# A change to a kernel

A Trainium2 kernel in raw Bass. Each change is traced through the code before it is run; then its result is given, and at the end why.

## The inputs

From the reference program:

~~~python
kernel_name = 'mk_decoder_postln_d1_seqx_r4_3ec612'
~~~

The reference program's inputs, by name, type and shape:

~~~text
x: float32 [8, 256, 256]
ctx_1024: float32 [8, 256, 256]
L0_attn_w_qkv: float32 [256, 768]
L0_attn_b_qkv: float32 [768]
L0_attn_w_proj: float32 [256, 256]
L0_attn_b_proj: float32 [256]
L0_xattn_Wq: float32 [256, 256]
L0_xattn_Wk: float32 [256, 256]
L0_xattn_Wv: float32 [256, 256]
L0_xattn_gru_wih: float32 [768, 256]
L0_xattn_gru_whh: float32 [768, 256]
L0_xattn_gru_bih: float32 [768]
L0_xattn_gru_bhh: float32 [768]
L0_xattn_slot_norm_w: float32 [256]
L0_xattn_input_norm_w: float32 [256]
L0_ffn_expert_sel: float32 [16, 256]
L0_ffn_keys: float32 [16, 256, 64]
L0_ffn_values: float32 [16, 64, 256]
L0_ffn_route_scale: float32 [1]
~~~

## The kernel

This version passes the check below. Parts that the changes do not touch are left out, as marked.

~~~python
from contextlib import ExitStack
import concourse.bass as bass
from concourse import mybir
F32, F32R, BF16 = mybir.dt.float32, mybir.dt.float32r, mybir.dt.bfloat16
ALU = mybir.AluOpType
ACT = mybir.ActivationFunctionType
AX = mybir.AxisListType
B, T, D = 8, 256, 256
P = 128
H, DH = 16, 16
NT = T // P
NC = D // P
G3 = 3 * D
NE, EH, TOPK = 16, 64, 4
NH = NE * EH // P
ITERS = 3
PAIRS = B // 2
LN_EPS, RMS_EPS = 1e-5, 1e-6
MASKED = -1e30
HI, LO = 0, 1
PASSES = ((HI, HI), (HI, LO), (LO, HI))
HI_FIRST = ((HI, HI), (LO, HI), (HI, LO))
UNITS = 2 * ITERS
QUADS = 4 * B
LEAD = 4
TAIL = 8
HIDDEN = 6
K_ROWS = 2 * 3 * DH
CROSS_LINKS = UNITS * 2 + 2 * 2
EXPERT_LINKS = 2 * 11
EXPERT_LINKS_BEFORE = 9
def due(per, i, k, back=0, step=1):
    return (i * per + (1 - back) * per + k) * step
def pair_of(quad, c):
    return 2 * (quad % 4) + c
def after(engine, signal, count):
    if count > 0:
        engine.wait_ge(signal, count)
def decoder_layer(nc, x, xT, ctx, w_qkv, w_proj, wq, wk, wv, wihT, whhT, eselT, keys, values, cols, lines, out):
    stack = ExitStack()
    with stack:
        def sb(name, shape, dt=F32, where=stack):
            return where.enter_context(nc.sbuf_tensor(name, shape, dt))
        def sem(name):
            return stack.enter_context(nc.semaphore(name))
        events = []
        passed = sem("passed")
        def event(name, per, step=1):
            events.append((sem(name), per * step))
            return events[-1][0]
# ... lines 51 to 136 left out
        q_rows = nc.dram_tensor("q_rows", (B, 8, 48, NC * T), F32, kind="Internal").ap()
        k_rows = nc.dram_tensor("k_rows", (B, 8, 48, NC * T), F32, kind="Internal").ap()
# ... lines 139 to 147 left out
        logT = sb("logT", [NE, 2, T])
        x2T_hl = sb("x2T_hl", [P, 2, 2, NC, T], F32R)
        sv = ExitStack()
        spread32 = sb("spread32", [P, NH, P], where=sv)
        sv.close()
        values_hl = sb("values_hl", [P, 2, NH, D], F32R)
        x2 = sb("x2", [P, B * NT, D])
        keys_hl = sb("keys_hl", [P, 2, NC, NE * EH], F32R)
        prb = sb("prb", [P, NT, 24])
        prbx = sb("prbx", [P, NT, 24])
        top8 = sb("top8", [P, NT, 8])
        gate = sb("gate", [P, NT, NE])
        gsum = sb("gsum", [P, NT])
        ginv = sb("ginv", [P, NT])
        gateT_hl = sb("gateT_hl", [P, 2, T], F32R)
        spread = sb("spread", [P, NH, P], F32R)
        st = ExitStack()
        st_ihT = sb("st_ihT", [P, NC, G3], where=st)
        st.close()
        s2 = ExitStack()
        hidden = sb("hidden", [P, NC, T], where=s2)
        s_max = sb("s_max", [P, 2, NT], where=s2)
        s_sum = sb("s_sum", [P, 2, NT], where=s2)
        s_inv = sb("s_inv", [P, 2, NT], where=s2)
        tot = sb("tot", [P, T], where=s2)
        inv_tot = sb("inv_tot", [P, T], where=s2)
        cand = sb("cand", [P, NC, T], where=s2)
        diff = sb("diff", [P, NC, T], where=s2)
        stats2 = sb("stats2", [P, 2 * NT, 6], where=s2)
        mv2 = sb("mv2", [P, 2 * NT, 2], where=s2)
        std2 = sb("std2", [P, 2, 2, NT], where=s2)
        s2.close()
        bank = [stack.enter_context(nc.psum_tensor(f"bank{n}", [P, 512], F32)) for n in range(8)]
        def halves(b):
            return bank[b][:, :].rearrange("p (a n) -> p a n", a=2)
        w_in = [sem(f"w_in{n}") for n in range(9)]
        consts = sem("consts")
        prep_mm = sem("prep_mm")
        prep_act = sem("prep_act")
        prep_pool = sem("prep_pool")
        prep_dve = sem("prep_dve")
        ffn_in, ffn_hi, ffn_lo = sem("ffn_in"), sem("ffn_hi"), sem("ffn_lo")
        x_arr = [sem(f"x_arr{j}") for j in range(2)]
        xT_arr, xT_hi, xT_lo = sem("xT_arr"), sem("xT_hi"), sem("xT_lo")
        xr_ok = sem("xr_ok")
        q_mm, q_hi, q_lo = sem("q_mm"), sem("q_hi"), sem("q_lo")
        k_mm, k_hi, k_lo = sem("k_mm"), sem("k_hi"), sem("k_lo")
        v_mm, v_ok = sem("v_mm"), sem("v_ok")
        xT_first = [sem(f"xT_first{b}") for b in range(2)]
        spot_in, spot_ok = sem("spot_in"), sem("spot_ok")
        set_mm, set_q, set_k = sem("set_mm"), sem("set_q"), sem("set_k")
        rows_out = [sem(f"rows_out{b}") for b in range(2)]
        ops_in = [[sem(f"ops_in{b}{h}") for h in range(2)] for b in range(2)]
        n_mm, max_ok = sem("n_mm"), sem("max_ok")
        neg_mm, neg_ok = sem("neg_mm"), sem("neg_ok")
        neg_in = [sem(f"neg_in{h}") for h in range(2)]
        t_mm, exp_ok, sel_ok, pv_mm = sem("t_mm"), sem("exp_ok"), sem("sel_ok"), sem("pv_mm")
        a_ok, yT_mm, inv_ok, yn_ok = sem("a_ok"), sem("yT_mm"), sem("inv_ok"), sem("yn_ok")
        y_mm, y_hi, y_lo = sem("y_mm"), sem("y_hi"), sem("y_lo")
        pr_mm, u1_ok = sem("pr_mm"), sem("u1_ok")
        ln1, var1, rstd1, x1_ok = sem("ln1"), sem("var1"), sem("rstd1"), sem("x1_ok")
        x1T_mm, x1T_ok = sem("x1T_mm"), sem("x1T_ok")
        c_arr = [event(f"c_arr{j}", 1, 16) for j in range(2)]
        c_sq, c_mean, c_rstd, c_kept = event("c_sq", 2), event("c_mean", 2), event("c_rstd", 2), event("c_kept", 1)
        cT_mm, cT_hi, cT_lo = event("cT_mm", 2), event("cT_hi", 2), event("cT_lo", 2)
        kT_mm, kT_hi, kT_lo = event("kT_mm", 2), event("kT_hi", 2), event("kT_lo", 2)
        vg_mm, vg_hi, vg_lo = event("vg_mm", 6), event("vg_hi", 6), event("vg_lo", 6)
        sl_ok, sl_hi, sl_lo = event("sl_ok", UNITS), event("sl_hi", UNITS), event("sl_lo", UNITS)
        sq_ok, sq_sum = event("sq_ok", UNITS), event("sq_sum", UNITS)
        ss_mm, ms_ok, rs_ok = event("ss_mm", UNITS), event("ms_ok", UNITS), event("rs_ok", UNITS)
        rb_mm, rb_ok = event("rb_mm", UNITS), event("rb_ok", UNITS)
        sc_mm, sc_ok = event("sc_mm", UNITS), event("sc_ok", UNITS)
        smax_ok, e_ok, z_ok = event("smax_ok", UNITS), event("e_ok", UNITS), event("z_ok", UNITS)
        si_ok, sh_ok = event("si_ok", UNITS), event("sh_ok", UNITS)
        tt_mm, tt_ok, it_ok = event("tt_mm", UNITS), event("tt_ok", UNITS), event("it_ok", UNITS)
        at_ok, at_hi, at_lo = event("at_ok", UNITS), event("at_hi", UNITS), event("at_lo", UNITS)
        r_mm, z_mm, hn_mm, xn_mm = (event(n, UNITS) for n in ("r_mm", "z_mm", "hn_mm", "xn_mm"))
        r_ok, zt_ok, g_ok, np_ok, n_ok, hb_ok = (event(n, UNITS) for n in ("r_ok", "zt_ok", "g_ok", "np_ok", "n_ok", "hb_ok"))
        uu_ok, uT_mm = event("uu_ok", 2), event("uT_mm", 2)
        var2, rstd2, x2_ok = event("var2", 2), event("rstd2", 2), event("x2_ok", 2)
        xf_ok = event("xf_ok", 2)
        tT_mm, tT_hi, tT_lo = event("tT_mm", 2), event("tT_hi", 2), event("tT_lo", 2)
        lg_mm, lg_ok, lT_mm, lx_ok = event("lg_mm", 2), event("lg_ok", 2), event("lT_mm", 2), event("lx_ok", 2)
        gt_ok, gT_mm, gT_hi, gT_lo = event("gt_ok", 2), event("gT_mm", 2), event("gT_hi", 2), event("gT_lo", 2)
        h_mm, h_relu, gb_mm = event("h_mm", 8), event("h_relu", 8), event("gb_mm", 8)
        h_ok, h_hi, h_lo = event("h_ok", 8), event("h_hi", 8), event("h_lo", 8)
        o_mm, u3_ok = event("o_mm", 2), event("u3_ok", 2)
        var3, rstd3, y_ok = event("var3", 2), event("rstd3", 2), event("y_ok", 2)
        stored = [event(f"stored{j}", 1, 16) for j in range(2)]
        cross_chain, expert_chain, last_chain = sem("cross_chain"), sem("expert_chain"), sem("last_chain")
        links = [0]
        def next_link():
            links[0] += 1
            return links[0]
        BESIDE = {(0, 0): [("neg", 4, 1), ("k", 2, 2)], (0, 1): [("k", 2, 3)], (1, 1): [("yT", 2, -1)],
                  (2, 0): [("neg", 4, 2), ("v", 2, 2)], (2, 1): [("y", 2, -1)],
                  (3, 0): [("x1T", 2, -2)], (3, 1): [("pr", 2, -1)],
                  (4, 0): [("neg", 4, 3), ("v", 2, 3)], (5, 1): [("yT", 2, 0)],
                  (6, 0): [("neg", 4, 4), ("q", 2, 4)], (6, 1): [("y", 2, 0)],
                  (7, 0): [("x1T", 2, -1), ("q", 2, 5)], (7, 1): [("pr", 2, 0)]}
        BOUNDS = {"neg": (0, 16), "k": (2, 8), "q": (2, 8), "v": (2, 8), "yT": (0, 8), "y": (0, 8), "pr": (0, 8), "x1T": (0, 8)}
        QUADS_AND_TAIL = range(-LEAD, QUADS + TAIL)
        FIRST_BESIDE = {(-4, 0): [("v", 0), ("v", 1)], (-1, 2): [("w", 0)], (0, 2): [("w", 1)], (1, 0): [("w", 2)],
                        (1, 2): [("w", 3)], (2, 2): [("w", 4)]}
        def beside(quad, third):
            period, place = divmod(quad, 8)
            work = list(FIRST_BESIDE.get((quad, third), ()))
            for name, per, first in BESIDE.get((place, third), ()):
                low, high = BOUNDS[name]
                if low <= per * period + first < high:
                    work.append((name, per * period + first))
            return work
        W_READ = (12, 13, 14, 15, 16)
        BESIDE_BANK, BESIDE_FREE = {}, {}
        turn, freed = 0, {6: None, 7: None}
        for quad in QUADS_AND_TAIL:
            for third in range(3):
                for name, n in beside(quad, third):
                    turn += turn % 2 == 0 and (name, n) == ("x1T", B - 1)
                    for part in range(2 if name == "yT" else 1):
                        b = 6 + turn % 2
                        BESIDE_BANK[name, n, part], BESIDE_FREE[name, n, part] = b, freed[b]
                        freed[b] = {"neg": (neg_ok, n + 1), "k": (k_lo, n + 1), "q": (q_lo, n + 1), "v": (v_ok, n + 1), "w": (prep_dve, W_READ[n] if name == "w" else 0),
                                    "yT": (yn_ok, 2 * n + part + 1), "y": (y_lo, n + 1), "pr": (u1_ok, n + 1),
                                    "x1T": (x1T_ok, n + 1)}[name]
                        turn += 1
        VALUE_BLOCKS = [(c, blocks) for c in range(NC) for blocks in (slice(0, 4 * P), slice(4 * P, G3))]
        def set_bank(s, use):
            return 2 + (3 * s + use) % 4
        def context(j):
            cT, kT, *vg = ((0, 1, 3, 2, 0), (1, 0, 3, 6, 7))[j]
            jobs = [(("cT", j), cT, cT_lo, 2, 2 + j + 1), (("kT", j), kT, kT_lo, 2, 2 + j + 1)]
            return jobs + [(("vg", 3 * j + g), vg[g], vg_lo, 6, 6 + 3 * j + g + 1) for g in range(3)]
        def front(u):
            return [(("ss", u), MEANS_BANK[u], ms_ok, UNITS, u + 1), (("sc", u), 3, sc_ok, UNITS, u + 1), (("rb", u), 1, rb_ok, UNITS, u + 1)]
        def mid(u):
            return [(("tt", u), 2, tt_ok, UNITS, u + 1), (("r", u), 4, r_ok, UNITS, u + 1), (("z", u), 5, zt_ok, UNITS, u + 1),
                    (("hn", u), 6, hb_ok, UNITS, u + 1)]
        def back(u):
            return [(("xn", u), 7, np_ok, UNITS, u + 1)]
        MEANS_BANK = [0] * (UNITS + 1) + [1]
        jobs2 = []
        for u in range(UNITS):
            jobs2 += (front(u + 1) if 0 < u < UNITS - 1 else front(u + 1)[1:]) + back(u)
            jobs2 += context(0)[:1] if u == 4 else []
            jobs2 += mid(u + 1) if u + 1 < UNITS else []
            jobs2 += front(UNITS)[:1] + context(0)[1:] + context(1)[:1] if u == 4 else []
        jobs2 += context(1)[1:2] + mid(UNITS)[:1] + context(1)[2:] + [(("uT", 0), 2, x2_ok, 2, 1)] + front(UNITS + 1)[:1]
        jobs2 += mid(UNITS)[1:] + [(("uT", 1), 0, x2_ok, 2, 2)]
        BANK2 = {job[0]: job[1] for job in jobs2}
        FIRST_BANK = {("cT", 0): (0, max_ok, 3 * QUADS), ("kT", 0): (1, max_ok, 3 * QUADS),
                      ("vg", 0): (0, cT_lo, due(2, -1, 3)), ("vg", 1): (1, kT_lo, due(2, -1, 3)),
                      ("vg", 2): (0, vg_lo, due(6, -1, 7)), ("cT", 1): (1, vg_lo, due(6, -1, 8)),
                      ("kT", 1): (0, vg_lo, due(6, -1, 9)), ("vg", 3): (1, cT_lo, due(2, -1, 4)),
                      ("vg", 4): (1, vg_lo, due(6, -1, 10)), ("vg", 5): (0, kT_lo, due(2, -1, 4)),
                      ("ss", UNITS): (2, exp_ok, 3 * QUADS), ("sc", UNITS): (3, exp_ok, 3 * QUADS),
                      ("rb", UNITS): (2, ms_ok, due(UNITS, -1, UNITS + 1)),
                      ("ss", UNITS + 1): (2, rb_ok, due(UNITS, -1, UNITS + 1)), ("tt", UNITS): (2, ms_ok, due(UNITS, -1, UNITS + 2)),
                      ("r", UNITS): (4, a_ok, 2 * B - 1), ("z", UNITS): (5, a_ok, 2 * B), ("hn", UNITS): (6, x1T_ok, B - 1)}
        def context_bank(key, first):
            return FIRST_BANK[key][0] if first else BANK2[key]
        EXPERT_ORDER = [("gb", 0), ("gb", 1), ("gT", 1), ("h", 4), ("gb", 2), ("h", 5), ("gb", 3), ("tT", 0),
                        ("h", 6), ("gb", 4), ("h", 7), ("gb", 5), ("tT", 1), ("gb", 6), ("lg", 0), ("gb", 7),
                        ("half", 0), ("lT", 0), ("o", 0), ("lg", 1), ("half", 1), ("gT", 0), ("o", 1), ("lT", 1),
                        ("h", 0), ("h", 1), ("h", 2), ("h", 3)]
        FIRST_ORDER = [("gb", 0), ("gb", 1), ("h", 4), ("h", 5), ("gb", 2), ("h", 6), ("gb", 3), ("gT", 1), ("h", 7), ("gb", 4), ("tT", 0)] + EXPERT_ORDER[11:]
        AHEAD = (("tT", 0), ("tT", 1), ("lg", 0), ("lT", 0), ("lg", 1), ("gT", 0), ("lT", 1), ("h", 0), ("h", 1), ("h", 2), ("h", 3))
        FIRST_TEXT = (1, 3)
        LAST_TEXT = (0, 2)
        jobs3 = []
        for name, n in EXPERT_ORDER:
            b, signal, per = {"tT": (n, tT_lo, 2), "lg": (n, lg_ok, 2), "lT": (n, lx_ok, 2), "gT": (n, gT_lo, 2),
                              "h": (4 + n % 2, h_relu, 8), "gb": (6 + n % 2, h_ok, 8), "half": (2 + n, u3_ok, 2), "o": (2 + n, u3_ok, 2)}[name]
            jobs3.append(((name, n), b, signal, per, n + 1 + (per if (name, n) in AHEAD else 0)))
        def bank_free(jobs, i, key, final=False):
            at = [job[0] for job in jobs].index(key)
            b = jobs[at][1]
            before = [job for job in jobs[:at] if job[1] == b and not (final and job[4] > job[3])]
            last = [job for job in jobs if job[1] == b][-1]
            _, _, signal, per, k = before[-1] if before else last
            return b, signal, due(per, i, k, back=0 if before else 1)
        def split3(pe, dst, left, right, first, last):
            for n, (a, b) in enumerate(PASSES):
                mm = pe.matmul(dst, left(a), right(b), start=first and n == 0, stop=last and n == 2,
                               skip_group_check=True)
            return mm
        def transpose4(pe, b, src):
            for c in range(2):
                for t in range(2):
                    mm = pe.transpose(halves(b)[:, c, t * P:(t + 1) * P], src(t, c), ident[:, :])
            return mm
        VG_ROWS = (((0, 2, 0),), ((0, 1, 0), (1, 1, 1)), ((0, 2, 1),))
        def f32(ap):
            return ap.bitcast(F32)
        block = stack.enter_context(nc.Block())
        @block.sync
        def _(sp):
            def rows(w, n):
                return w.rearrange("(c p) n -> p c n", p=P)
            def load_x(n):
                after(sp, u1_ok, n - 1)
                sp.dma_start(x_in[:, n % 2, :, :], x[n, :, :].rearrange("(t p) d -> p t d", p=P)).then_inc(x_arr[n % 2], 16)
            def load_xT(pair):
                after(sp, xT_lo, 2 * pair)
                sp.dma_start(xT_in[:, :, :], rows(xT[pair, :, :], NC)).then_inc(xT_arr, 16)
            def rows_of(mem, n):
                return mem[n, :, :, :].rearrange("s (a d) w -> s d a w", a=3)
            def write_q(pair, b):
                sp.wait_ge(q_lo, 2 * pair + 2)
                dst = rows_of(q_rows, 2 * pair + b)
                hi = f32(q_hl[:, HI, b, :, :]).rearrange("p c t -> p (c t)")
                for part in range(2):
                    sp.dma_start(dst[:, :, part, :], hi).then_inc(rows_out[b], 16)
                sp.dma_start(dst[:, :, 2, :], f32(q_hl[:, LO, b, :, :]).rearrange("p c t -> p (c t)")).then_inc(rows_out[b], 16)
            def write_k(pair, b):
                sp.wait_ge(k_lo, 2 * pair + 2)
                dst = rows_of(k_rows, 2 * pair + b)
                hi = f32(k_hl[:, HI, b, :, :]).rearrange("p c t -> p (c t)")
                for part in range(0, 3, 2):
                    sp.dma_start(dst[:, :, part, :], hi).then_inc(rows_out[b], 16)
                sp.dma_start(dst[:, :, 1, :], f32(k_hl[:, LO, b, :, :]).rearrange("p c t -> p (c t)")).then_inc(rows_out[b], 16)
            def operands(n, half):
                sp.wait_ge(rows_out[n % 2], 16 * 6 * ((n + 1) // 2))
                after(sp, t_mm, 3 * (4 * (n - 2) + 2 * half + 2))
                pairs = slice(4 * half, 4 * half + 4)
                for e in range(2):
                    sp.dma_start(f32(q_op[48 * e:48 * e + 48, n % 2, e, pairs, :]).rearrange("p q t -> p (q t)"),
                                 q_rows[n, :, :, :].rearrange("(s e) r w -> e r s w", e=2)[e, :, 2 * half:2 * half + 2, :]
                                 ).then_inc(ops_in[n % 2][half], 16)
                sp.dma_start(f32(k_op[0:K_ROWS, n % 2, pairs, :]).rearrange("p q t -> p (q t)"),
                             k_rows[n, :, :, :].rearrange("(s e) r w -> (e r) s w", e=2)[:, 2 * half:2 * half + 2, :]
                             ).then_inc(ops_in[n % 2][half], 16)
            def maxima(hh):
                n, half = hh // 2, hh % 2
                sp.wait_ge(neg_ok, hh + 1)
                for e in range(2):
                    sp.dma_start(f32(q_op[K_ROWS:K_ROWS + 1, n % 2, e, 4 * half:4 * half + 4, :]),
                                 f32(negT[4 * e:4 * e + 4, hh % 2, :])).then_inc(neg_in[hh % 2], 16)
            sp.dma_start(cols_sb[:, :], cols).then_inc(w_in[0], 16)
            sp.dma_start(st_qkv[:, 0, :, :], rows(w_qkv[0, :, :], NC)).then_inc(w_in[1], 16)
            sp.dma_start(xT_in[:, :, 0:T], rows(xT[0, :, :], NC)[:, :, 0:T]).then_inc(xT_first[0], 16)
            sp.dma_start(st_qkv[:, 1, :, :], rows(w_qkv[1, :, :], NC)).then_inc(w_in[2], 16)
            sp.dma_start(xT_in[:, :, T:], rows(xT[0, :, :], NC)[:, :, T:]).then_inc(xT_first[1], 16)
            sp.dma_start(st_qkv[:, 2, :, :], rows(w_qkv[2, :, :], NC)).then_inc(w_in[3], 16)
            sp.dma_start(st_wk[:, :, :], rows(wk, NC)).then_inc(w_in[5], 16)
            sp.dma_start(st_wq[:, :, :], rows(wq, NC)).then_inc(w_in[5], 16)
            sp.dma_start(lines_sb[:, :, :], lines.rearrange("p (a n) -> p a n", a=2)).then_inc(w_in[4], 16)
            sp.dma_start(st_wv[:, :, :], rows(wv, NC)).then_inc(w_in[6], 16)
            sp.dma_start(st_ihT[:, :, :], rows(wihT, NC)).then_inc(w_in[6], 16)
            sp.dma_start(st_hhT[:, :, :], rows(whhT, NC)).then_inc(w_in[7], 16)
            sp.dma_start(st_proj[:, :, :], rows(w_proj, NC)).then_inc(w_in[8], 16)
            sp.dma_start(st_esel[:, :, :], rows(eselT, NC)).then_inc(w_in[8], 16)
            load_xT(1)
            write_q(0, 1)
            write_k(0, 1)
            load_x(0)
            load_x(1)
            for quad in QUADS_AND_TAIL:
                period, place = divmod(quad, 8)
                if 0 <= quad < QUADS - 8:
                    for signal, count in events[quad::QUADS - 8]:
                        sp.sem_inc(signal, count)
                if quad == QUADS - 10:
                    for j in range(2):
                        sp.dma_start(c_in[:, j, :, :], ctx[j, :, :].rearrange("(t p) d -> p t d", p=P)).then_inc(c_arr[j], 16)
                if place == 0:
                    if 1 <= 2 * period + 1 < B:
                        operands(2 * period + 1, 1)
                    if 1 <= period + 1 < PAIRS:
                        write_q(period + 1, 0)
                    if 2 <= 2 * period < B:
                        load_x(2 * period)
                elif place == 1 and 1 <= period + 1 < PAIRS:
                    write_k(period + 1, 0)
                elif place == 2 and 2 <= 2 * period + 2 < B:
                    operands(2 * period + 2, 0)
                    write_q(period + 1, 1)
                elif place == 3 and 1 <= period + 1 < PAIRS:
                    write_k(period + 1, 1)
                elif place == 4:
                    if 2 <= 2 * period + 2 < B:
                        operands(2 * period + 2, 1)
                    if 2 <= 2 * period + 1 < B:
                        load_x(2 * period + 1)
                elif place == 6:
                    if 1 <= 2 * period + 3 < B:
                        after(sp, consts, 14 if period == -1 else 0)
                        operands(2 * period + 3, 0)
                    if 2 <= period + 3 < PAIRS:
                        load_xT(period + 3)
                if quad % 2 == 0 and 0 <= quad // 2 + 1 < 2 * B:
                    maxima(quad // 2 + 1)
            sp.wait_ge(x1T_ok, B)
            def load_context(i):
                for j in range(2):
                    sp.wait_ge(cT_mm, due(2, i, j + 1, back=1))
                    sp.sem_inc(passed, 1)
                    sp.wait_ge(c_sq, due(2, i, j + 1, back=1))
                    sp.sem_inc(passed, 1)
                    sp.dma_start(c_in[:, j, :, :], ctx[i * 2 + j, :, :].rearrange("(t p) d -> p t d", p=P)).then_inc(c_arr[j], 16)
            sp.dma_start(st_keys[:, :, :], rows(keys, NC)).then_inc(ffn_in, 16)
            sp.dma_start(st_values[:, :, :], rows(values, NH)).then_inc(ffn_in, 16)
            with sp.Fori(1, PAIRS) as i:
                load_context(i)
            with sp.Fori(0, PAIRS) as i:
                for j in range(2):
                    sp.wait_ge(y_ok, due(2, i, j + 1))
                    sp.sem_inc(passed, 1)
                    sp.dma_start(out[i * 2 + j, :, :].rearrange("(t p) d -> p t d", p=P), y_out[:, j, :, :]).then_inc(stored[j], 16)
            for j in range(2):
                sp.wait_ge(stored[j], 16 * (PAIRS + 1))
        @block.gpsimd
        def _(pool):
            pool.memset(mean_col[:, :], 1.0 / D).then_inc(consts, 1)
            pool.memset(ident[:, :], 0.0).then_inc(consts, 1)
            pool.memset(mask32[:, :], 0.0).then_inc(consts, 1)
            pool.wait_ge(consts, 3)
            pool.affine_select(out=ident[:, :], in_=ident[:, :], compare_op=ALU.not_equal, fill=1.0,
                               base=0, pattern=[[-1, P]], channel_multiplier=1).then_inc(consts, 1)
            pool.affine_select(out=mask32[:, :], in_=mask32[:, :], compare_op=ALU.is_ge, fill=MASKED,
                               base=0, pattern=[[-1, P]], channel_multiplier=1).then_inc(consts, 1)
            pool.wait_ge(consts, 5)
            pool.tensor_copy(ident16[:, :], ident[:, :]).then_inc(consts, 1)
            for e in range(4):
                pool.tensor_copy(mask16[:, e, :], mask32[:, :]).then_inc(consts, 1)
            pool.memset(half_neg[:, :], -0.5).then_inc(consts, 1)
            pool.memset(f32(spot[:, :, :]), 0.0).then_inc(consts, 1)
            pool.wait_ge(consts, 12)
            pool.wait_ge(spot_in, 1)
            def rows_of_part(kind, e, part):
                at = 3 * DH * e + DH * part
                pool.tensor_copy(spot[:, kind, at:at + DH], spot_col[:, e, :]).then_inc(spot_ok, 1)
# ... lines 480 to 496 left out
            def rstd(i, var, ev, std, k, slot):
                pool.wait_ge(var, due(2, i, k))
                pool.tensor_tensor(std[:, 1, :], std[:, 0, :], half_neg[:, :], ALU.pow).then_inc(ev, 1)
            def text_lo(piece):
                pool.wait_ge(xT_hi, piece + 1)
                pool.tensor_tensor(xT_hl[:, LO, piece % 2, :], xT_in[:, piece % 2, :], f32(xT_hl[:, HI, piece % 2, :]),
                                   ALU.subtract).then_inc(xT_lo, 1)
# ... lines 504 to 508 left out
            def causal(tile, quad, third):
                pool.wait_ge(exp_ok, 3 * quad + third + 1)
                pool.affine_select(out=tile, in_=tile, compare_op=ALU.is_ge, fill=0.0, base=0,
                                   pattern=[[0, 4], [1, P]], channel_multiplier=-1).then_inc(sel_ok, 1)
            def inverse_std(n):
                pool.wait_ge(var1, n + 1)
                pool.tensor_tensor(std1[:, n % 2, 1, :], std1[:, n % 2, 0, :], half_neg[:, :], ALU.pow).then_inc(rstd1, 1)
            def context_scale(r):
                for j in range(2):
                    pool.wait_ge(c_mean, due(2, r, 2 + j + 1))
                    pool.tensor_tensor(c_rs[:, j, :], c_ms[:, j, :], half_neg[:, :], ALU.pow).then_inc(c_rstd, 1)
            def add_squares(i, u):
                pool.wait_ge(sq_ok, due(UNITS, i, u + 1))
                pool.tensor_tensor(sq[:, 0, :], sq[:, 0, :], sq[:, 1, :], ALU.add).then_inc(sq_sum, 1)
            def next_slots_lo(i, j):
                pool.wait_ge(sl_hi, due(UNITS, i, UNITS + j + 1))
                pool.tensor_tensor(slots_hl[:, j, LO, :, :], x1T[:, :, bass.ds((i + 1) * (2 * T) + j * T, T)],
                                   f32(slots_hl[:, j, HI, :, :]), ALU.subtract).then_inc(sl_lo, 1)
            def slot_norm(i, u):
                j = u % 2
                pool.wait_ge(ms_ok, due(UNITS, i, u + 1))
                pool.tensor_tensor(s_rs[:, j, :], s_ms[:, j, :], half_neg[:, :], ALU.pow).then_inc(rs_ok, 1)
# ... lines 531 to 614 left out
            def experts(i, first=False):
                for j in range(2):
                    for g in range(4):
                        n = 4 * j + g
                        pool.wait_ge(h_hi, due(8, i, n + 1))
                        pool.tensor_tensor(hid_hl[:, j, LO, 2 * g:2 * g + 2, :], hid[:, n % HIDDEN, :, :],
                                           f32(hid_hl[:, j, HI, 2 * g:2 * g + 2, :]), ALU.subtract).then_inc(h_lo, 1)
                        if first and n == 4:
                            rstd(PAIRS - 1, var2, rstd2, std2[:, 1], 2, 1)
                for j in range(2):
                    rstd(i, var3, rstd3, std3, j + 1, j)
# ... lines 626 to 629 left out
        def _(act):
            def copy(dst, src, **kw):
                return act.activation(dst, src, ACT.Copy, **kw)
# ... lines 633 to 647 left out
            def queries_hi(n, b):
                operand_hi(n, q_mm, q_hl, bq_col[:, n % 2:n % 2 + 1], q_hi, b)
            def keys_hi(n, b):
                operand_hi(n, k_mm, k_hl, bq_col[:, NC + n % 2:NC + n % 2 + 1], k_hi, b)
            def first_text_hi(batch):
                act.wait_ge(xT_first[batch], 16)
                copy(xT_hl[:, HI, :, batch * T:(batch + 1) * T], xT_in[:, :, batch * T:(batch + 1) * T]).then_inc(xT_hi, 1)
# ... lines 655 to 659 left out
            def set_queries(s):
                for e in range(2):
                    act.wait_ge(set_mm, 3 * s + e + 1)
                    copy(q_op[0:K_ROWS, 0, e, 2 * s:2 * s + 2, :], halves(set_bank(s, e))[0:K_ROWS, :, :]).then_inc(set_q, 1)
            def maxima_out(hh):
                act.wait_ge(neg_mm, hh + 1)
                after(act, neg_in[hh % 2], 32 * (hh // 2))
                copy(negT[:, hh % 2, :], bank[BESIDE_BANK["neg", hh, 0]][0:8, 0:T]).then_inc(neg_ok, 1)
            def exps(quad, third):
# ... lines 669 to 671 left out
                act.activation(dst, bank[2 + (3 * quad + third) % 2][:, :].rearrange("p (h n) -> p h n", h=4 if third == 2 else 2),
                               ACT.Exp).then_inc(exp_ok, 1)
            def heads_out(n, half):
                act.wait_ge(pv_mm, 4 * n + 2 * half + 2)
                after(act, yT_mm, 2 * n)
                copy(a_sb[:, half, :], bank[4 + half][:, :]).then_inc(a_ok, 1)
            def heads_hi(n):
                act.wait_ge(y_mm, n + 1)
                after(act, pr_mm, n)
                copy(y_hl[:, HI, :, :], halves(BESIDE_BANK["y", n, 0])).then_inc(y_hi, 1)
            def text_out(n):
                act.wait_ge(x1T_mm, n + 1)
                copy(x1T[:, :, n * T:(n + 1) * T], halves(BESIDE_BANK["x1T", n, 0])).then_inc(x1T_ok, 1)
# ... lines 685 to 689 left out
            def context_text_hi(r, j, first=False):
                act.wait_ge(cT_mm, due(2, r, 2 + j + 1))
                act.wait_ge(vg_mm, due(6, r, 6 + 3 * j))
                copy(cT_hl[:, HI, :, :], halves(context_bank(("cT", j), first))).then_inc(cT_hi, 1)
# ... lines 694 to 707 left out
            def context_hi(r, j):
                context_keys_hi(r, j)
                for g in range(3):
                    context_values_hi(r, j, g)
# ... lines 712 to 717 left out
            def next_text(i, j):
                return x1T[:, :, bass.ds((i + 1) * (2 * T) + j * T, T)]
# ... lines 720 to 727 left out
            def scale(i, u, b=1):
                act.wait_ge(rb_mm, due(UNITS, i, u + 1))
                copy(rs_bc[:, u % 2, :], bank[b][:, 0:T]).then_inc(rb_ok, 1)
# ... lines 731 to 859 left out
            def cross(i, last=False):
# ... lines 861 to 884 left out
                for u in range(UNITS):
# ... lines 886 to 899 left out
                    if last and u < 4:
                        part, staged = ((keys_hl, st_keys), (values_hl, st_values))[u // 2]
                        half = slice(u % 2 * (NC if u < 2 else NH) // 2, (u % 2 + 1) * (NC if u < 2 else NH) // 2)
                        act.wait_ge(ffn_in, 32)
                        act.wait_ge(consts, 25)
                        copy(part[:, HI, half, :], staged[:, half, :]).then_inc(ffn_hi, 1)
                    if u < 4:
                        hidden_out(i, u + 1)
# ... lines 908 to 948 left out
            def experts(i, last, first=False):
                def hidden_hi(n):
                    j, g = n // 4, n % 4
                    act.wait_ge(h_ok, due(8, i, n + 1))
                    act.wait_ge(o_mm, due(2, i, j + 1, back=1))
                    copy(hid_hl[:, j, HI, 2 * g:2 * g + 2, :], hid[:, n % HIDDEN, :, :]).then_inc(h_hi, 1)
                hidden_hi(0)
                if not first:
                    gates_hi(i, 1, 1)
                hidden_hi(1)
                relu(i, 4)
                if not first:
                    hidden_hi(2)
                relu(i, 5)
                if first:
                    gates_hi(0, 1, FIRST_TEXT[1])
                    hidden_hi(2)
                hidden_hi(3)
                relu(i, 6)
                if not (last or first):
                    expert_text_hi(i + 1, 0, 0)
                hidden_hi(4)
                relu(i, 7)
                if first:
                    expert_text_hi(i + 1, 0, 0)
                hidden_hi(5)
                hidden_hi(6)
                hidden_hi(7)
                if not last:
                    expert_text_hi(i + 1, 1, 1)
                    exp_logits(i + 1, 0, 0)
                    gates_hi(i + 1, 0, 0)
                    exp_logits(i + 1, 1, 1)
                    for n in range(4):
                        relu(i + 1, n)
# ... lines 984 to 996 left out
            def sub_hi(dst, src, hi):
                return dve.tensor_tensor(dst, src, f32(hi), ALU.subtract)
# ... lines 999 to 1003 left out
            def text_lo(piece):
                dve.wait_ge(xT_hi, piece + 1)
                sub_hi(xT_hl[:, LO, piece % 2, :], xT_in[:, piece % 2, :], xT_hl[:, HI, piece % 2, :]).then_inc(xT_lo, 1)
# ... lines 1007 to 1016 left out
            def set_keys(s):
                dve.wait_ge(set_mm, 3 * s + 3)
                dve.tensor_copy(k_op[0:K_ROWS, 0, 2 * s:2 * s + 2, :], halves(set_bank(s, 2))[0:K_ROWS, :, :]).then_inc(set_k, 1)
# ... lines 1020 to 1023 left out
            def queries_lo(n, b):
                operand_lo(n, q_hl, bq_col[:, n % 2:n % 2 + 1], q_hi, q_lo, b)
            def keys_lo(n, b):
                operand_lo(n, k_hl, bq_col[:, NC + n % 2:NC + n % 2 + 1], k_hi, k_lo, b)
# ... lines 1028 to 1059 left out
            def heads_lo(n):
                dve.wait_ge(y_hi, n + 1)
                sub_hi(y_hl[:, LO, :, :], halves(BESIDE_BANK["y", n, 0]), y_hl[:, HI, :, :]).then_inc(y_lo, 1)
# ... lines 1063 to 1088 left out
            def context_text_lo(r, j, first=False):
                dve.wait_ge(cT_hi, due(2, r, 2 + j + 1))
                sub_hi(cT_hl[:, LO, :, :], halves(context_bank(("cT", j), first)), cT_hl[:, HI, :, :]).then_inc(cT_lo, 1)
# ... lines 1092 to 1148 left out
            def keep_scale(i):
                dve.wait_ge(c_rstd, due(2, i, 2 + 2))
                dve.tensor_copy(c_now[:, :, :], c_rs[:, :, :]).then_inc(c_kept, 1)
# ... lines 1152 to 1284 left out
            def layer_norm(i, chain, per, src, stats, mv, std, var, rstd, k, result, ok):
                moments(i, chain, per, src, stats, mv, std, var)
                normal(i, src, mv, std, rstd, k, result, ok)
# ... lines 1288 to 1292 left out
            def expert_text_lo(i, j, b):
                dve.wait_ge(tT_hi, due(2, i, j + 1))
                sub_hi(x2T_hl[:, j, LO, :, :], halves(b), x2T_hl[:, j, HI, :, :]).then_inc(tT_lo, 1)
            def logits(i, j, b):
                dve.wait_ge(lg_mm, due(2, i, j + 1))
                dve.tensor_copy(logT[:, j, :], bank[b][0:NE, 0:T]).then_inc(lg_ok, 1)
            def route(i, r, j):
                def linked():
                    dve.wait_ge(expert_chain, i * EXPERT_LINKS + next_link())
# ... lines 1302 to 1330 left out
            def gates_lo(i, j, b):
                dve.wait_ge(gT_hi, due(2, i, j + 1))
                sub_hi(gateT_hl[32:32 + NE, j, :], bank[b][0:NE, 0:T], gateT_hl[0:NE, j, :]).then_inc(gT_lo, 1)
# ... lines 1334 to 1384 left out
                def norm(j):
                    normal(i, lambda t: halves(BANK2["uT", j])[:, t, :], mv2[:, j * NT:(j + 1) * NT], std2[:, j], rstd2, j + 1,
                           lambda t: x2[:, bass.ds(i * (2 * NT) + j * NT + t, 1), :], x2_ok)
# ... lines 1388 to 1443 left out
            def last_norm(j):
                normal(PAIRS - 1, lambda t: halves(LAST_TEXT[j])[:, t, :], mv2[:, j * NT:(j + 1) * NT], std2[:, j], rstd2, j + 1,
                       lambda t: x2[:, 2 * NT * (PAIRS - 1) + j * NT + t, :], x2_ok)
            def text(i, j):
                dve.wait_ge(tT_mm, due(2, i, j + 1, back=1))
                dve.sem_inc(passed, 1)
                dve.tensor_copy(x2f[:, j, :, :], x2[:, bass.ds(i * (2 * NT) + j * NT, NT), :]).then_inc(xf_ok, 1)
            def experts(i, last, first=False):
                links[0] = EXPERT_LINKS_BEFORE * (1 if first else 2)
                def gated(n):
                    dve.wait_ge(h_relu, due(8, i, n + 1))
                    dve.wait_ge(gb_mm, due(8, i, n + 1))
                    dve.tensor_tensor(hid[:, n % HIDDEN, :, :], halves(6 + n % 2), hid[:, n % HIDDEN, :, :], ALU.mult).then_inc(h_ok, 1)
                gated(0)
                if not first:
                    gates_lo(i, 1, 1)
                gated(1)
                if first:
                    route(0, 0, 1)
                elif not last:
                    text(i + 1, 0)
                gated(2)
                if first:
                    last_norm(0)
                    gates_lo(0, 1, FIRST_TEXT[1])
                elif not last:
                    text(i + 1, 1)
                gated(3)
                if first:
                    text(1, 0)
                    text(1, 1)
                gated(4)
                if first:
                    last_moments(1)
                elif not last:
                    expert_text_lo(i + 1, 0, 0)
                gated(5)
                if first:
                    expert_text_lo(i + 1, 0, 0)
                gated(6)
                if first:
                    last_norm(1)
                gated(7)
                if not last:
                    logits(i + 1, 0, 0)
                    expert_text_lo(i + 1, 1, 1)
                    route(i, i + 1, 0)
                    logits(i + 1, 1, 1)
                for j in range(2):
                    if j and not last:
                        gates_lo(i + 1, 0, 0)
                    dve.wait_ge(o_mm, due(2, i, j + 1))
                    dve.wait_ge(y_ok, due(2, i, 1 if j else 2, back=1 - j))
                    dve.tensor_tensor(u3[:, :, :], halves(2 + j), x2[:, bass.ds(i * (2 * NT) + j * NT, NT), :], ALU.add).then_inc(u3_ok, 1)
                    dve.wait_ge(u3_ok, due(2, i, j + 1))
                    dve.wait_ge(stored[j], due(1, i, 1, back=1, step=16))
                    moments(i, expert_chain, EXPERT_LINKS, lambda t: u3[:, t, :], stats3, mv3, std3, var3)
                    if j and not last:
                        route(i, i + 1, 1)
                    normal(i, lambda t: u3[:, t, :], mv3, std3, rstd3, j + 1, lambda t: y_out[:, j, t, :], y_ok)
                assert last or links[0] == 2 * EXPERT_LINKS_BEFORE + EXPERT_LINKS
# ... lines 1505 to 1509 left out
        def _(pe):
# ... lines 1511 to 1634 left out
            def context_values_of(r, j, g, first=False):
                b = free_bank(r, ("vg", 3 * j + g), first)
                for half in range(2):
                    t, blk = divmod(2 * g + half, 3)
                    for c in range(NC):
                        mm = split3(pe, halves(b)[:, half, :], lambda a: cT_hl[:, a, c, t * P:(t + 1) * P],
                                    lambda a: v_w_hl[:, a, c, blk * D:(blk + 1) * D], c == 0, c == 1)
                mm.then_inc(vg_mm, 1)
            def context_values(r, j):
                for g in range(3):
                    context_values_of(r, j, g)
# ... lines 1646 to 1723 left out
                                    lambda a: xT_hl[:, a, c, batch * T:(batch + 1) * T], c == 0, c == 1)
                mm.then_inc((q_mm, k_mm)[which], 1)
            def set_rows(s):
                if s == 0:
                    pe.wait_ge(spot_ok, 12)
                    pe.wait_ge(q_lo, 1)
                    pe.wait_ge(k_lo, 1)
                for use in range(3):
                    fill = 3 * s + use
                    b = set_bank(s, use)
                    if fill == 3:
                        pe.wait_ge(q_lo, 2)
                    elif fill > 3 and (fill - 4) % 3 == 2:
                        pe.wait_ge(set_k, (fill - 4) // 3 + 1)
                    elif fill > 3:
                        pe.wait_ge(set_q, 2 * ((fill - 4) // 3) + (fill - 4) % 3 + 1)
                    rows = slice(32 * s, 32 * s + 32)
                    hl, high, low = (q_hl, use, 2 + use) if use < 2 else (k_hl, 4, 5)
                    pe.matmul(bank[b][0:K_ROWS, :], spot[rows, high, :], hl[rows, HI, 0, :, :], start=True, stop=False)
                    pe.matmul(bank[b][0:K_ROWS, :], spot[rows, low, :], hl[rows, LO, 0, :, :], start=False, stop=True
                              ).then_inc(set_mm, 1)
            def context_weights(n, b):
                if n == 0:
                    pe.wait_ge(w_in[5], 32)
                    for c in range(NC):
                        for o in range(NC):
                            mm = pe.matmul(halves(b)[:, c, :], st_wk[:, o, c * P:(c + 1) * P], st_wq[:, o, :], start=o == 0, stop=o == 1)
                else:
                    pe.wait_ge(w_in[6], 32)
                    c, blocks = VALUE_BLOCKS[n - 1]
                    for o in range(NC):
                        mm = pe.matmul(bank[b][:, 0:blocks.stop - blocks.start], st_wv[:, o, c * P:(c + 1) * P], st_ihT[:, o, blocks],
                                       start=o == 0, stop=o == 1)
                mm.then_inc(prep_mm, 1)
            pe.wait_ge(prep_dve, 2)
            pe.wait_ge(xT_lo, 1)
            project_first(4, 0, 0)
            pe.wait_ge(prep_dve, 3)
            project_first(6, 0, 1)
            pe.wait_ge(xT_lo, 2)
            project_first(5, 1, 0)
            set_rows(0)
            project_first(7, 1, 1)
            for s in range(1, 4):
                set_rows(s)
            pe.wait_ge(prep_dve, 4)
            pe.wait_ge(k_lo, 2)
            pe.wait_ge(consts, 19)
            for quad in QUADS_AND_TAIL:
                for third in range(3):
                    if quad + LEAD < QUADS:
                        natural(quad + LEAD, third)
                    if 0 <= quad < QUADS:
                        turned(quad, third)
                    if third == 2 and 0 <= quad - 1 < QUADS:
                        heads(quad - 1)
                    for name, n in beside(quad, third):
                        work_beside(name, n)
                first_context(quad)
            def text_logits(i, j, b):
                pe.wait_ge(tT_lo, due(2, i, j + 1))
                for c in range(NC):
                    mm = split3(pe, bank[b][0:NE, 0:T], lambda a: eselT_hl[:, a, c, :], lambda a: x2T_hl[:, j, a, c, :], c == 0, c == 1)
                mm.then_inc(lg_mm, 1)
            def turned_logits(i, j, b):
                pe.wait_ge(lg_ok, due(2, i, j + 1))
                pe.sem_inc(passed, 1)
                for t in range(NT):
                    mm = pe.transpose(bank[b][:, t * NE:(t + 1) * NE], logT[:, j, t * P:(t + 1) * P], ident[0:NE, 0:NE])
                mm.then_inc(lT_mm, 1)
            def turned_gates(i, j, b):
                pe.wait_ge(gt_ok, due(2, i, j + 1))
                for t in range(NT):
                    mm = pe.transpose(bank[b][0:NE, t * P:(t + 1) * P], gate[:, t, :], ident[:, :])
                mm.then_inc(gT_mm, 1)
            def keys_of(n, b):
                j, g = n // 4, n % 4
                for half in range(2):
                    m = 2 * g + half
                    for c in range(NC):
                        mm = split3(pe, halves(b)[:, half, :], lambda a: keys_hl[:, a, c, m * P:(m + 1) * P],
                                    lambda a: x2T_hl[:, j, a, c, :], c == 0, c == 1)
                mm.then_inc(h_mm, 1)
            def cross(i, last=False):
                def inputs(u):
                    j = u % 2
                    pe.wait_ge(at_hi, due(UNITS, i, u + 1))
                    pe.wait_ge(vg_lo, due(6, i, 3 * j + 3))
                    for n, b, ev in ((0, 4, r_mm), (2, 7, xn_mm), (1, 5, z_mm)):
                        if n == 2:
                            b, read, count = bank_free(jobs2, i, ("xn", u))
                            pe.wait_ge(read, count)
                        for a, (v_part, at_part) in enumerate(HI_FIRST):
                            if n == 0 and at_part == LO:
                                pe.wait_ge(at_lo, due(UNITS, i, u + 1))
                            for m in range(NC):
                                for t in range(NT):
                                    r, q = divmod(n * D + m * P, D)
                                    mm = pe.matmul(halves(b)[:, m, :], vg_hl[:, j, v_part, 3 * t + r, q:q + P], attn_hl[:, j, at_part, t, :],
                                                   start=n == 2 and a + m + t == 0, stop=True, skip_group_check=True)
                        mm.then_inc(ev, 1)
                def text(j):
                    if last:
                        b, read, count = LAST_TEXT[j], (ms_ok, tt_ok)[j], due(UNITS, i, UNITS)
                    else:
                        b, read, count = bank_free(jobs2, i, ("uT", j))
                    pe.wait_ge(read, count)
                    pe.wait_ge(uu_ok, due(2, i, j + 1))
                    transpose4(pe, b, lambda c, t: slots[:, j, c, t * P:(t + 1) * P]).then_inc(uT_mm, 1)
                for u in range(UNITS):
                    if 0 < u < UNITS - 1:
                        mean_squares(i, u + 1)
                    if u + 1 < UNITS or not last:
                        scores(i, u + 1)
                        scales(i, u + 1)
                    inputs(u)
                    if u == 4 and not last:
                        context_text(i, 0)
                    if u + 1 < UNITS:
                        state(i, u + 1, ("r",))
                        totals(i, u + 1)
                        state(i, u + 1, ("z", "hn"))
                    if u == 4 and last:
                        pe.wait_ge(consts, 25)
                        pe.wait_ge(rb_ok, due(UNITS, i, UNITS))
                        pe.wait_ge(sc_ok, due(UNITS, i, UNITS))
                        for j in range(2):
                            transpose4(pe, FIRST_TEXT[j], lambda t, c: x2[:, j * NT + t, c * P:(c + 1) * P]).then_inc(tT_mm, 1)
                        text(0)
                    if u == 4 and not last:
                        mean_squares(i, UNITS)
                        context_keys(i, 0)
                        context_values(i, 0)
                        context_text(i, 1)
                if not last:
                    context_keys(i, 1)
                    totals(i, UNITS)
                    context_values(i, 1)
                    text(0)
                    mean_squares(i, UNITS + 1)
                    state(i, UNITS)
                if last:
                    pe.wait_ge(ffn_lo, 8)
                    text_logits(0, 0, FIRST_TEXT[0])
                    text_logits(0, 1, FIRST_TEXT[1])
                    pe.wait_ge(r_ok, due(UNITS, i, UNITS))
                    keys_of(0, 4)
                    turned_logits(0, 0, FIRST_TEXT[0])
                    turned_logits(0, 1, FIRST_TEXT[1])
                    pe.wait_ge(zt_ok, due(UNITS, i, UNITS))
                    keys_of(1, 5)
                    for n in (2, 3):
                        pe.wait_ge(h_relu, due(8, 0, n - 1))
                        keys_of(n, 4 + n % 2)
                    pe.wait_ge(lx_ok, due(2, 0, 1))
                    turned_gates(0, 0, FIRST_TEXT[0])
                    text(1)
                else:
                    text(1)
            with pe.Fori(0, PAIRS - 1) as i:
                cross(i)
            cross(PAIRS - 1, last=True)
            def text(j):
                transpose4(pe, j, lambda t, c: x2f[:, j, t, c * P:(c + 1) * P]).then_inc(tT_mm, 1)
            def experts(i, last, first=False):
                for name, n in FIRST_ORDER if first else EXPERT_ORDER:
                    ahead = (name, n) in AHEAD
                    if ahead and last:
                        continue
                    if first and (name, n) == ("gT", 1):
                        pe.wait_ge(lx_ok, due(2, 0, 2))
                        turned_gates(0, 1, FIRST_TEXT[1])
                        continue
                    if first and (name, n) in (("tT", 0), ("half", 0)):
                        pe.wait_ge(x2_ok, due(2, PAIRS - 1, 1 if name == "tT" else 2))
                    b, read, count = bank_free(jobs3, i, (name, n), last)
                    if name != "o":
                        pe.wait_ge(read, count)
                    j = n // 4 if name in ("h", "gb") else n
                    g = n % 4
                    r = i + 1 if ahead else i
                    if name == "tT":
                        pe.wait_ge(xf_ok, due(2, i, j + 1))
                        text(j)
                    elif name == "lg":
                        text_logits(r, j, b)
                    elif name == "lT":
                        turned_logits(r, j, b)
                    elif name == "gT":
                        turned_gates(r, j, b)
                    elif name == "h":
                        keys_of(n, b)
                    elif name == "gb":
                        pe.wait_ge(gT_lo, due(2, i, j + 1))
                        for half in range(2):
                            mm = pe.matmul(halves(b)[:, half, :], spread[:, 2 * g + half, :], gateT_hl[:, j, :], start=True, stop=True)
                        mm.then_inc(gb_mm, 1)
                    else:
                        t = 1 if name == "o" else 0
                        pe.wait_ge(h_lo, due(8, i, 4 * j + 4))
                        for m in range(NH):
                            mm = split3(pe, halves(b)[:, t, :], lambda a: hid_hl[:, j, a, m, t * P:(t + 1) * P],
                                        lambda a: values_hl[:, a, m, :], m == 0, m == NH - 1)
                        if name == "o":
                            mm.then_inc(o_mm, 1)
            experts(0, False, True)
            with pe.Fori(1, PAIRS - 1) as i:
                experts(i, False)
            experts(PAIRS - 1, True)
def laid_out(inputs):
    import numpy as _np
    def of(name):
        return _np.asarray(inputs[name])
    def by_column(name):
        return of(name).reshape(-1, P).T
    order = _np.arange(D).reshape(2, 4, 2, DH).transpose(1, 0, 2, 3).reshape(D)
    w_qkv = of('L0_attn_w_qkv').reshape(D, 3, D).transpose(1, 0, 2)
    cols = [by_column('L0_attn_b_qkv')[:, 0:2 * NC], by_column('L0_xattn_gru_bih'), by_column('L0_xattn_gru_bhh'),
            by_column('L0_xattn_slot_norm_w'), by_column('L0_xattn_input_norm_w'),
            _np.broadcast_to(of('L0_ffn_route_scale'), (P, 1))]
    lines = [_np.broadcast_to(of('L0_attn_b_qkv')[2 * D:][order], (P, D)), _np.broadcast_to(of('L0_attn_b_proj'), (P, D))]
    return {
        'x': of('x'), 'xT': of('x').reshape(PAIRS, 2 * T, D).transpose(0, 2, 1), 'ctx': of('ctx_1024'), 'w_qkv': _np.stack([w_qkv[0], w_qkv[1], w_qkv[2][:, order]]),
        'w_proj': of('L0_attn_w_proj')[order],
        'wq': of('L0_xattn_Wq'), 'wk': of('L0_xattn_Wk'), 'wv': of('L0_xattn_Wv'),
        'wihT': of('L0_xattn_gru_wih').T, 'whhT': of('L0_xattn_gru_whh').T, 'eselT': of('L0_ffn_expert_sel').T,
        'keys': of('L0_ffn_keys').transpose(1, 0, 2).reshape(D, NE * EH), 'values': of('L0_ffn_values').reshape(NE * EH, D),
        'cols': _np.concatenate(cols, axis=1), 'lines': _np.concatenate(lines, axis=1),
    }
def kernel(**inputs):
    import numpy as _np
    import concourse.bacc as _bacc
    from concourse import mybir as _mybir
    from concourse.bass_utils import run_bass_kernel_spmd as _run
    nc = _bacc.Bacc("TRN2", target_bir_lowering=False, num_devices=1)
    arrays, args = {}, {}
    for name, a in laid_out(inputs).items():
        a = _np.ascontiguousarray(a)
        arrays[f"in_{name}_dram"] = a
        args[name] = nc.dram_tensor(f"in_{name}_dram", a.shape, _mybir.dt.from_np(a.dtype), kind="ExternalInput").ap()
    args["out"] = nc.dram_tensor("out_dram", (B, T, D), _mybir.dt.float32, kind="ExternalOutput").ap()
    decoder_layer(nc, **args)
    r = _run(nc, [arrays], core_ids=[0])
    return r.results[0]["out_dram"]
~~~

## The check

Each version is built for the chip and then run in the instruction-level simulator with its race detector on. The run must end, and the outputs must be finite and agree with the reference within bounds. A version can fail by a data race, a semaphore race, a deadlock, NaN or inf, wrong values, a read of memory that it has not written, or a refusal by the build. The simulator fills memory that was never written with NaN and refuses most reads of bytes that still belong to an earlier tile.

## Change 1, to the kernel above

~~~diff
--- before.py
+++ after.py
@@ -310,7 +310,10 @@
                         ("h", 6), ("gb", 4), ("h", 7), ("gb", 5), ("tT", 1), ("gb", 6), ("lg", 0), ("gb", 7),
                         ("half", 0), ("lT", 0), ("o", 0), ("lg", 1), ("half", 1), ("gT", 0), ("o", 1), ("lT", 1),
                         ("h", 0), ("h", 1), ("h", 2), ("h", 3)]
-        FIRST_ORDER = [("gb", 0), ("gb", 1), ("h", 4), ("h", 5), ("gb", 2), ("h", 6), ("gb", 3), ("gT", 1), ("h", 7), ("gb", 4), ("tT", 0)] + EXPERT_ORDER[11:]
+        FIRST_ORDER = [("gb", 0), ("gb", 1), ("h", 4), ("h", 5), ("gb", 2), ("h", 6), ("gb", 3), ("gT", 1), ("h", 7), ("gb", 4),
+                       ("tT", 0), ("gb", 5), ("tT", 1), ("gb", 6), ("gb", 7), ("lg", 0)] + EXPERT_ORDER[15:]
+        LAST_ORDER = [("gb", 0), ("gb", 1), ("gT", 1), ("h", 4), ("gb", 2), ("h", 5), ("gb", 3), ("h", 6), ("gb", 4), ("h", 7), ("gb", 5),
+                      ("half", 0), ("gb", 6), ("gb", 7), ("o", 0), ("half", 1), ("o", 1)]
         AHEAD = (("tT", 0), ("tT", 1), ("lg", 0), ("lT", 0), ("lg", 1), ("gT", 0), ("lT", 1), ("h", 0), ("h", 1), ("h", 2), ("h", 3))
         FIRST_TEXT = (1, 3)
         LAST_TEXT = (0, 2)
@@ -1886,10 +1889,8 @@
             def text(j):
                 transpose4(pe, j, lambda t, c: x2f[:, j, t, c * P:(c + 1) * P]).then_inc(tT_mm, 1)
             def experts(i, last, first=False):
-                for name, n in FIRST_ORDER if first else EXPERT_ORDER:
+                for name, n in FIRST_ORDER if first else LAST_ORDER if last else EXPERT_ORDER:
                     ahead = (name, n) in AHEAD
-                    if ahead and last:
-                        continue
                     if first and (name, n) == ("gT", 1):
                         pe.wait_ge(lx_ok, due(2, 0, 2))
                         turned_gates(0, 1, FIRST_TEXT[1])
~~~

### Trace

1. Hunks, in order.
   - `FIRST_ORDER` is spelled out as far as `("gb", 7), ("lg", 0)` and then takes `EXPERT_ORDER[15:]` instead of `[11:]`. It touches banks 0, 6 and 7, `gb_mm`, `h_ok`, `lg_mm`.
   - `LAST_ORDER` is new. It moves `("half", 0)` ahead of gb 6 and gb 7 and touches banks 2, 6 and 7, `h_lo`, `u3_ok`.
   - PE `experts` picks `LAST_ORDER` when `last`, and the `continue` for ahead jobs is removed.

2. `LAST_ORDER` against the old filtered list. Old, without AHEAD: gb0 gb1 gT1 h4 gb2 h5 gb3 h6 gb4 h7 gb5 gb6 gb7 half0 o0 half1 o1, 17 jobs. New: the same 17, each once, with half0 after gb5. `("gT", 1)` is not in AHEAD, so its presence is right. No AHEAD name remains, so dropping the `continue` changes nothing there.

3. Can half0, placed early, block PE for ever? It waits `h_lo` at `due(8, 3, 4)` = 36, which needs hidden 0..3, hence gb0..gb3. All four are issued earlier, and DVE `gated(3)` needs no gb6. Its bank wait falls to the last job on bank 2, o0: `u3_ok` at `due(2, 3, 1, back=1)` = 7, from iteration 2. Both can be met, and no cycle forms.

4. Does half0 share a bank with a neighbour? It writes bank 2; gb6 and gb7 write 6 and 7. half0 still precedes o0 in bank 2. The waits of gb6 and gb7 come from `jobs3`, not from the new order: `h_ok` 5 and 6 of the trip. That move stands.

5. `FIRST_ORDER`, counted by index in `EXPERT_ORDER`. First printed row, 0..7: gb0 gb1 gT1 h4 gb2 h5 gb3 tT0. Second row: h6 is 8, gb4 9, h7 10, gb5 11, tT1 12, gb6 13, lg0 14, gb7 15. half0 is 16. The slice `[15:]` therefore begins with `("gb", 7)`. The new list reads ... gb6, gb7, lg0, gb7, half0, lT0, ... The name gb7 is issued twice in the first trip.

6. What does the second gb7 wait for? `bank_free(jobs3, 0, ("gb", 7), False)` gives bank 7, whose earlier job is gb5, with `h_ok` at `due(8, 0, 6)` = 14. It also waits `gT_lo` at `due(2, 0, 2)` = 4. Both were met before the first gb7. Then two `pe.matmul(halves(b)[:, half, :], ...)` rewrite the whole of bank 7, and `gb_mm` rises again.

7. Who reads bank 7 meanwhile? DVE `gated(7)`: it waits `h_relu` 16 and `gb_mm` 16, then runs `dve.tensor_tensor(hid..., halves(6 + n % 2), ...)` with 6 + 7 % 2 = 7. `gb_mm` starts at 8 from the SP fills, so the first gb7 makes it 16 and releases this read. The read's completion is `h_ok` 16, and the second gb7 asks only for 14.

8. Does lg0, between the two, order them? lg0 waits for bank 0, `tT_lo` at `due(2, 0, 3)` = 5, and `text_logits(1, 0, 0)` waits `tT_lo` at `due(2, 1, 1)` = 5. That increment is `expert_text_lo(i + 1, 0, 0)`, which DVE issues after `gated(4)` and before `gated(5)`. It says nothing of `gated(7)`. `lg_ok`, which follows `gated(7)` on DVE, is not waited on here. The write and the read stay unordered. The Trainium skill's PSUM page says that a TensorE write with a VectorE read on one bank and quadrant is a collision that the hardware does not arbitrate.

9. Do equal bytes excuse it? `spread` and `gateT_hl[:, 1]` give the same product, but the access is still an unordered write under a read.

10. Later consequence. After trip 0 `gb_mm` is 17 rather than 16. In trip 1 `gated(0)` waits `due(8, 1, 1)` = 17, already met before gb0 of that trip writes bank 6. The other waits there, on `h_relu`, concern `hid`, not bank 6. So from then on the `gb_mm` wait of every gated read is met one gb early: a second race, with stale gates possible.

11. Does the extra job hang anything? It only raises a count and its own waits are met. Nothing in the build counts gb jobs in the printed lines; the `links` assert is on DVE and unaffected. The operands are those of the legal first gb7.

12. Ranking. The first fault met is the duplicate gb7 in trip 0, overwriting bank 7 with no wait on `gated(7)`; it is unordered on every schedule. The off-by-one `gb_mm` in trip 1 follows. Wrong values would come after either. The forecast is a data race on PSUM bank 7.

Verdict before the run: it fails with a data race (chance of passing: 2 in 100).

### Result

The version failed with a data race.

~~~text
PsumBankConflict: PSUM bank conflict (core 0): DVE READ(bank7) and the earlier PE WRITE(bank7) both use PSUM bank 7, partitions 0-31, and nothing orders them: the earlier instruction is PE instruction #3984 and engine DVE is only synchronized with PE instructions through #3976.
Prior Instruction I-7380 :  PE Matmult out=[dt.float32@bank7_set+256:[[512, 128], [1, 256]]] in=[dt.float32r@gateT_hl_set+256:[[512, 128], [1, 256]], dt.float32r@spread_set+896:[[1024, 128], [1, 128]]] start_tensor_calc=True stop_tensor_calc=True tile_size=(128, 128) tile_position=(0, 0)  update:S[gb_mm]++1
Current Instruction I-3507 : DVE TensorTensor wait:S[gb_mm]>=16 out=[dt.float32@hid_set+512:[[3072, 128], [1, 512]]] in=[dt.float32@bank7_set:[[512, 128], [1, 512]], dt.float32@hid_set+512:[[3072, 128], [1, 512]]] op=AluOpType.mult  update:S[h_ok]++1
~~~

## Trying a fix

Steps 5 to 7 found this. PE #3984, reading `spread_set+896` and writing `bank7_set+256`, fits the second gb7; DVE, at `gb_mm` >= 16, is synchronized only through #3976. `EXPERT_ORDER[15:]` repeats gb7, so the slice has to begin at index 16, half0.

~~~diff
--- before.py
+++ after.py
@@ -312,5 +312,5 @@
                         ("h", 0), ("h", 1), ("h", 2), ("h", 3)]
         FIRST_ORDER = [("gb", 0), ("gb", 1), ("h", 4), ("h", 5), ("gb", 2), ("h", 6), ("gb", 3), ("gT", 1), ("h", 7), ("gb", 4),
-                       ("tT", 0), ("gb", 5), ("tT", 1), ("gb", 6), ("gb", 7), ("lg", 0)] + EXPERT_ORDER[15:]
+                       ("tT", 0), ("gb", 5), ("tT", 1), ("gb", 6), ("gb", 7), ("lg", 0)] + EXPERT_ORDER[16:]
         LAST_ORDER = [("gb", 0), ("gb", 1), ("gT", 1), ("h", 4), ("gb", 2), ("h", 5), ("gb", 3), ("h", 6), ("gb", 4), ("h", 7), ("gb", 5),
                       ("half", 0), ("gb", 6), ("gb", 7), ("o", 0), ("half", 1), ("o", 1)]
~~~

Each gb job is then issued once, so `gb_mm` reaches 16 at gb7 and the next trip starts on the right count. The kept moves remain: lg0 follows gb7 on another bank, and half0 of the last trip waits for `h_lo` 36 and `u3_ok` 7, both reachable without gb6. A fault hidden in left-out lines that relied on the old order is the remaining risk, and a small one. Chance of passing: 93 in 100.

The patched version passed the check.

The run confirms that with the slice from index 16 the program ends, without a race and with values in bounds; it was not run on a chip. The patch cures the fault: the duplicate matmuls and their extra `gb_mm` increment are gone. It adds no wait and gives up nothing of the change. The two moves, lg 0 after gb 7 and half 0 before gb 6, passed together, so neither was tested alone.

## Why change 1 failed

The deciding rule, from the message and the Trainium skill's PSUM page, is that two engines on one bank and quadrant need an order. That page says the hardware does not arbitrate and colliding readers mostly get wrong data, so a chip is exposed too (not run). Before the change, `EXPERT_ORDER[11:]` began at gb 5, right after the written-out gb 4 and tT 0, so gb 7 came once.

The trace in hindsight. The forecast was right. Steps 5 to 7 decided it.

Step 8 is false in "which DVE issues after `gated(4)` and before `gated(5)`". With `first`, `expert_text_lo(i + 1, 0, 0)` stands after `gated(5)` and before `gated(6)`. It still precedes `gated(7)`, so the conclusion holds.

The result bears out step 9: identical bytes do not excuse the access. The second fault, in step 10, follows from the code but no run showed it. The patched version lacks it, since gb 7 is issued once and `gb_mm` ends trip 0 at 16.

To carry over. When a job list is written out partly by hand and joined to a slice of another list, count the slice's first index and check that each job occurs once. A repeated job rewrites its bank under the old waits and shifts every later count of its semaphore.
